# A change to a kernel

A Trainium2 kernel in raw Bass. Each change is traced through the code before it is run; then its result is given, and at the end why.

## The inputs

From the reference program:

~~~python
kernel_name = 'mk_adaln_d1_jaxref_r4_c7d84d'
~~~

The reference program's inputs, by name, type and shape:

~~~text
L0_attn_x: float32 [2, 2048, 256]
L0_attn_Wqkv: float32 [256, 256]
L0_attn_temp: float32 [16, 1]
L0_attn_Wout: float32 [256, 256]
L0_attn_bout: float32 [256]
L0_ffn_g1: float32 [256]
L0_ffn_g2: float32 [256]
L0_ffn_Wq: float32 [256, 256]
L0_ffn_Wkc: float32 [64, 256]
L0_ffn_Wvc: float32 [64, 256]
L0_ffn_Wo: float32 [256, 256]
L0_ffn_Wr: float32 [8, 256]
L0_ffn_expert_bias: float32 [8]
L0_ffn_sW1: float32 [256, 256]
L0_ffn_sW2: float32 [256, 256]
L0_ffn_sW3: float32 [256, 256]
L0_ffn_eW1: float32 [8, 256, 256]
L0_ffn_eW2: float32 [8, 256, 256]
L0_ffn_eW3: float32 [8, 256, 256]
L0_c: float32 [2, 256]
L0_wmod: float32 [256, 1536]
~~~

## The kernel

This version passes the check below. Parts that the changes do not touch are left out, as marked.

~~~python
from contextlib import ExitStack
import concourse.bass as bass
from concourse import mybir
ALU = mybir.AluOpType
ACT = mybir.ActivationFunctionType
F32 = mybir.dt.float32
F32R = mybir.dt.float32r
I32 = mybir.dt.int32
AX = mybir.AxisListType.X
P = 128
D = 256
NB = 2
NT = 16
S = 2048
# ... lines 15 to 21 stand in the diff
NTI = 39
NSTEP = 32
NGS = 8 * NSTEP
NG = 4
NXG = 4
# ... lines 27 to 60 left out
max_mm 0 0 0 1; max_mm 0 0 0 2; q_hi 0 0 1; q_lo 0 0 1; rsqrt2 6; max_mm 0 0 0 3; max_mm 0 0 1 0;
max_mm 0 0 1 1; squares 7; max_mm 0 0 1 2; q_mm 0 0 2; max_mm 0 0 1 3; max_mm 0 0 2 0; q_hi 0 0 2;
q_lo 0 0 2; max_mm 0 0 2 1; rsqrt2 7; max_mm 0 0 2 2; max_mm 0 0 2 3; q_mm 0 0 3; max_mm 0 0 3 0;
max_mm 0 0 3 1; q_hi 0 0 3; q_lo 0 0 3; max_mm 0 0 3 2; max_mm 0 0 3 3; max_mm 0 0 4 0; max_mm 0 0 4 1;
max_mm 0 0 4 2; max_mm 0 0 4 3; max_mm 0 0 5 0; max_mm 0 0 5 1; max_mm 0 0 5 2; max_mm 0 0 5 3;
max_mm 0 0 6 0; max_mm 0 0 6 1; max_mm 0 0 6 2; max_mm 0 0 6 3; max_mm 0 0 7 0; max_mm 0 0 7 1;
max_mm 0 0 7 2; max_mm 0 0 7 3; max_row 0 0; max_turn 0 0;
""")
# ... lines 69 to 75 stand in the diff
        self.n, self.turn, self.count = 0, 0, {"a": 0, "v": 0}
        self.bank, self.pe, self.out, self.prev, self.held = {}, {}, {}, {}, {}
    def add(self, job, ring):
        for k, reader in enumerate(READERS.get(job[0], "")):
            b = ring[self.turn % len(ring)]
            self.turn += 1
            self.n += 1
            self.count[reader] += 1
# ... lines 84 to 87 left out
def spread(todo, a, b):
    return [(a + (b - a) * i / len(todo), j) for i, j in enumerate(todo)]
def staged(n, names, *args):
    k = len(names)
    return [(name, *args, i - s) for i in range(n + k - 1) for s, name in enumerate(names) if 0 <= i - s < n]
def pairs(todo, n):
    return [tuple(todo[i:i + n]) for i in range(0, len(todo), n)]
def max_jobs(bh, half):
    return ([("max_mm", bh, half, i, c) for i in range(8) for c in range(4)]
# ... lines 97 to 104 stand in the diff
    return staged(NT, ("rl_scale", "rl_turn", "rl_mm"), b)
def route_jobs(b, n):
    return pairs([("choose", b)] * 20, n) + pairs([("count", b)] + [("place", b)] * 24, n)
def scatter_jobs(b):
    return [("scatter", b, i) for i in range(NT)]
# ... lines 110 to 114 left out
def flat(todo):
    return [x for j in todo for x in (j if isinstance(j[0], tuple) else [j])] if todo else []
def loop_order():
    slots = {(gs, part): [] for gs in range(NGS) for part in range(4)}
    later = max_jobs(0, 1)
    for bh in range(8):
        todo = spread(later, 0, 41)
        if bh < 7:
# ... lines 123 to 131 stand in the diff
        if bh == 1:
            todo += spread(nx[:NT], 44, 92)
        if bh == 2:
            todo += spread(nx[NT:], 2, 50) + spread([("k_mm", 1, c) for c in range(4)], 54, 92)
        if bh == 3:
            todo += spread([("v_mm", 1, c) for c in range(4)], 20, 80)
        if bh == 4:
            todo += spread(norm_jobs(0), 62, 92)
# ... lines 140 to 147 left out
        todo = sorted(todo, key=lambda x: x[0])
        for i in range(NSTEP):
            gs = bh * NSTEP + i
            for part in range(3):
                if part == 0 and gs + 1 < NGS and i == NSTEP - 1:
                    slots[gs, 3] += [j for _, j in todo]
                    todo = []
                while todo and todo[0][0] <= 3 * i + part:
                    slots[gs, part].append(todo.pop(0)[1])
    return {k: flat(v) for k, v in slots.items()}
TILES = ([(None, i) for i in range(NT)] + [(0, i) for i in range(NTI)] + [(1, i) for i in range(NTI)]
         + [(None, NT + i) for i in range(NT)])
# ... lines 160 to 166 stand in the diff
            (22, 1, route_jobs(1, 5) + scatter_jobs(1)),
            (NT + NTI + 3, 0.5, combine_jobs(0)),
            (NT + 2 * NTI + 1, 1, combine_jobs(1))]
    order, todo = {}, []
    for s in range(-2, NTL + 2):
        todo += [(n, list(made)) for at, n, made in side if at == s]
        order[s] = []
        for n, left in todo:
            for _ in range(min(int(n * (s + 1)) - int(n * s), len(left))):
# ... lines 176 to 185 stand in the diff
    def wait_ge(self, sem, value):
        if self.had.get(sem.num, 0) < value:
            self.engine.wait_ge(sem, value)
            self.had[sem.num] = value
def run(work, todo):
    for name, *args in todo:
# ... lines 192 to 196 left out
def _build(nc, ctx, I, out):
    named = {}
    def sem(name):
        if name not in named:
            named[name] = ctx.enter_context(nc.semaphore(name))
        return named[name]
    def sb(name, shape, dt=F32, c=None):
        return (c or ctx).enter_context(nc.sbuf_tensor(name, shape, dt))
    PS = ctx.enter_context(nc.psum_tensor("PS", [P, 8, 512], F32))
    ident = sb("ident", [P, P])
    X2 = sb("X2", [P, NB * NT, D])
# ... lines 208 to 256 left out
        hh = sb("hh", [P, 3, 2, P], F32R, c=c)
        hl = sb("hl", [P, 3, 2, P], F32R, c=c)
        yo = sb("yo", [P, 3, D], c=c)
        y12 = sb("y12", [P, NG, 2, D], c=c)
# ... lines 261 to 272 stand in the diff
    c1 = ExitStack()
    x = sb("x", [P, NB * NT, D], c=c1)
    rows = sb("rows", [P, NB, 3, D], c=c1)
    st = sb("st", [P, 4, 6], c=c1)
# ... lines 277 to 292 left out
    LB = sb("LB", [P, 2, NB, 16], c=c1)
# ... lines 294 to 304 left out
    piE = X2[:, NT:NT + 8, :].rearrange("p (r t) d -> p r t d", r=2)
    piT = X2[:, NT + 8:2 * NT, :].rearrange("p a d -> p (a d)").rearrange("p (r c n) -> p r c n", r=2, c=2)
    junk = sb("junk", [P, 512], c=c1)
    wmod = W[1][:, :, :, :].rearrange("p a c n -> p (a c n)")[:, 0:12 * D].rearrange("p (c n) -> p c n", c=2)
    c1.close()
    QA2 = sb("QA2", [P, S], F32R, c=c3)
    QB2 = sb("QB2", [P, S], F32R, c=c3)
    KA1 = sb("KA1", [P, S], F32R, c=c3)
# ... lines 313 to 326 stand in the diff
    wl = sb("wl", [P, NE, 2, 768], F32R)
    xhf = xh[:, :, :, :].bitcast(F32)
    hhf = hh[:, :, :, :].bitcast(F32)
    xo = nxT[:, 1, 1024:2048].rearrange("p (s d) -> p s d", d=D)
# ... lines 331 to 337 left out
    banks = Banks()
# ... lines 339 to 341 left out
    for gs in range(NGS):
# ... lines 343 to 346 left out
    banks.turn = 0
# ... lines 348 to 350 left out
    def out_of(w, key):
        reader, value = banks.out[key]
        w.wait_ge(sem("act_out" if reader == "a" else "dve_out"), value)
    def pe_of(w, key):
        w.wait_ge(sem("pe_use"), banks.pe[key])
    def front_done(w):
        w.wait_ge(sem("pe_use"), front["pe"])
        w.wait_ge(sem("act_out"), front["a"])
        w.wait_ge(sem("dve_out"), front["v"])
        w.wait_ge(sem("h2"), 8)
        w.wait_ge(sem("x2"), 8)
        w.wait_ge(sem("ql"), 8)
        w.wait_ge(sem("qd"), 8)
        w.wait_ge(sem("kb"), 4)
        w.wait_ge(sem("xp"), 8)
        w.wait_ge(sem("dotg"), 16)
        w.wait_ge(sem("d_spill0"), 16)
        w.wait_ge(sem("d_spill1"), 16)
    def attention_done(w):
        pe_of(w, ("proj", 7, NT - 1, 0))
# ... lines 371 to 378 stand in the diff
    def q_free(w, bh):
        if bh < 2:
            pe_of(w, ("oproj", 1, 7, 0))
        elif bh == 2:
            front_done(w)
        else:
            w.wait_ge(sem("qk"), NSTEP * (bh - 2))
    def k_free(w, b):
        if b == 0:
# ... lines 388 to 398 stand in the diff
            pe_of(w, ("nx_turn" if b < 2 else "rl_turn", b % 2, i, 0))
    shared = [s for s in range(NTL) if TILES[s][0] is None]
    routed = [s for s in range(NTL) if TILES[s][0] is not None]
    nth = {s: k for k, s in enumerate(shared)} | {s: k for k, s in enumerate(routed)}
# ... lines 403 to 405 left out
    def keys_free(w):
        w.wait_ge(sem("qk"), 4 * NSTEP)
# ... lines 408 to 416 left out
    def added(w, n):
        if added_by_pool(n):
            w.wait_ge(sem("add_g"), sum(added_by_pool(m) for m in range(n + 1)))
        else:
            w.wait_ge(sem("add_v"), sum(not added_by_pool(m) for m in range(n + 1)))
# ... lines 422 to 428 left out
    def _(sp):
        w = Once(sp)
        def load_x(g):
            b, i = divmod(g, 4)
            sp.dma_start(x[:, 4 * g:4 * g + 4, :], tokens(I["x"], b)[:, 4 * i:4 * i + 4, :]).then_inc(sem(f"d_x{g}"), 16)
        def spill(b):
            out_of(w, ("oproj", b, 7, 0))
            sp.dma_start(tokens(x1d, b), x[:, b * NT:b * NT + NT, :]).then_inc(sem(f"d_spill{b}"), 16)
        def max_turn(bh, half):
# ... lines 438 to 442 left out
        def load_w(ex):
# ... lines 444 to 447 left out
            sp.dma_start(wst[:, k % 2, :, :], I["wexp"].rearrange("e (c p) n -> e p c n", p=P)[ex]).then_inc(
# ... lines 449 to 453 left out
        def fetch(s):
# ... lines 455 to 464 left out
            sp.dma_start(xg[:, q, :], xbuf[g][i * P:i * P + P, :]).then_inc(sem(f"d_xg{q}"), 16)
        def gather(n):
# ... lines 467 to 473 left out
            sp.dma_start(xo[:, s, :], tokens(x1d, b)[:, i, :]).then_inc(sem(f"d_xo{s}"), 16)
        def finish(n):
            b, i = n // NT, n % NT
            added(w, n)
            sp.dma_start(tokens(out, b)[:, i, :], X2[:, n, :]).then_inc(sem("d_out"), 16)
        sp.dma_start(ident[:, :], I["ident"]).then_inc(sem("d_ident"), 16)
        sp.dma_start(cT[:, :, :], I["cT"].rearrange("(c p) b -> p c b", p=P)).then_inc(sem("d_c"), 16)
        load_x(0)
        wms = I["wmod"].rearrange("(c p) n -> p c n", p=P)
        sp.dma_start(wmod[:, :, 0:512], wms[:, :, 0:512]).then_inc(sem("d_wm0"), 16)
        load_x(1)
        load_x(2)
        sp.dma_start(wmod[:, :, 512:1536], wms[:, :, 512:1536]).then_inc(sem("d_wm1"), 16)
        for g in range(3, 8):
            load_x(g)
        work = {"spill": spill, "max_turn": max_turn, "load_w": load_w, "split_down": split_down, "gather": gather,
# ... lines 490 to 496 stand in the diff
            for n in range(NTI // 3):
                sp.dma_start(zv[n], bc(zero, 3, 1)).then_inc(sem("d_zero"), 16)
        for gs in range(NGS):
            for part in (3, 0, 1, 2):
# ... lines 501 to 508 left out
    def _(act):
# ... lines 510 to 539 left out
        def logits(b, g):
# ... lines 541 to 544 left out
            act.activation(lT[:, r, :], PS[0:16, k, :], ACT.Copy).then_inc(sem("act_out"), 1)
# ... lines 546 to 549 left out
        def spread_pi(b, g):
# ... lines 551 to 554 left out
            act.activation(piE[:, r, :, :].rearrange("p t (h d) -> p (t h) d", d=16),
                           bc(le[:, b, 4 * g:4 * g + 4, :].rearrange("p t h -> p (t h)"), 16, 2),
                           ACT.Copy).then_inc(sem("pi_e"), 1)
# ... lines 558 to 585 left out
        def nx_turn(b, i):
# ... lines 587 to 589 left out
            act.activation(nxT[:, :, i * P:i * P + P], PS[:, k, 0:256].rearrange("p (c n) -> p c n", c=2),
                           ACT.Copy).then_inc(sem("act_out"), 1)
        def k_mm(b, c):
            k, cols = banks.bank["k_mm", b, c, 0], slice(c * 512, c * 512 + 512)
            pe_of(w, ("k_mm", b, c, 0))
            k_free(w, b)
            act.activation(KA[b][:, cols], PS[:, k, :], ACT.Copy).then_inc(sem("ka"), 1)
# ... lines 597 to 604 stand in the diff
            pe_of(w, ("q_mm", b, pair, c, 0))
            if n:
                w.wait_ge(sem("ql"), 2 * n)
            act.activation(qst[:, :], PS[:, k, :], ACT.Copy).then_inc(sem("act_out"), 1)
        def q_hi(b, pair, c):
            cols = slice(c * 512, c * 512 + 512)
            out_of(w, ("q_mm", b, pair, c, 0))
            for j in range(2):
                bh, r = 4 * b + 2 * pair + j, slice(64 * j, 64 * j + 64)
                q_free(w, bh)
                act.activation(QA[bh % 3][r, cols], qst[r, :], ACT.Copy).then_inc(sem("qh"), 1)
        def exp(gs):
            bk = 2 * (gs % 2)
            w.wait_ge(sem("qk"), gs + 1)
# ... lines 619 to 625 stand in the diff
            if gs >= 3:
                w.wait_ge(sem("av"), 2 * (gs - 2))
            act.activation(PH[:, gs % 3, :], PT[:, gs % 2, :], ACT.Copy).then_inc(sem("pt_h"), 1)
        def o_out(gs, n):
            bh, i = divmod(gs, NSTEP)
# ... lines 631 to 641 stand in the diff
            pe_of(w, ("rl_turn", 0, NT - 1, 0) if b else ("nx_turn", 1, NT - 1, 0))
            if n:
                w.wait_ge(sem("norm"), n)
            act.activation(nx[:, 0, :], X2[:, n, :], ACT.Square, accum_out=ssq2[:, n:n + 1]).then_inc(sem("norm"), 1)
        def norm_root(b):
            ts = slice(b * NT, b * NT + NT)
            w.wait_ge(sem("norm"), NT * (b + 1))
            w.wait_ge(sem("nx"), NT * (b + 1))
            act.activation(rs2[:, ts], ssq2[:, ts], ACT.Sqrt, bias=eps[:, 1:2], scale=1.0 / D).then_inc(sem("norm_r"), 1)
        def rl_turn(b, i):
# ... lines 652 to 658 left out
            act.activation(xT[:, i % 2, :, :], PS[:, k, 0:256].rearrange("p (c n) -> p c n", c=2),
                           ACT.Copy).then_inc(sem("act_out"), 1)
# ... lines 661 to 680 left out
        def split_down(ex):
            k = order.index(ex)
            hi = wsh if ex == NE else wh[:, ex, :, :]
            act.activation(hi[:, :, 512:768], wst[:, k % 2, :, 512:768], ACT.Copy).then_inc(sem("w_hi"), 1)
        def fetch(s):
# ... lines 686 to 692 left out
            act.activation(xg[:, s % NXG, :], X2[:, i, :], ACT.Copy, scale=rs2[:, i:i + 1]).then_inc(sem("xg"), 1)
        def split_x(s):
# ... lines 695 to 698 left out
            act.activation(xh[:, s % 3, :, :], PS[:, 0, 0:256].rearrange("p (c n) -> p c n", c=2),
                           ACT.Copy).then_inc(sem("xh"), 1)
# ... lines 701 to 705 left out
        def split_h(s):
# ... lines 707 to 709 left out
            act.activation(hh[:, s % 3, :, :], PS[:, 1, 0:256].rearrange("p (c n) -> p c n", c=2),
                           ACT.Copy).then_inc(sem("hh"), 1)
        def down(s):
# ... lines 713 to 719 left out
            act.activation(yo[:, r, :], PS[:, 5 + s % 2, 0:256], ACT.Copy).then_inc(sem("yo"), 1)
            w.wait_ge(sem("yo"), k + 1)
            act.dma_start(ybuf[g][i * P:i * P + P, :], yo[:, r, :]).then_inc(sem(f"d_y{r}"), 16)
        act.dma_start(tri[:, :, :], I["tri"]).then_inc(sem("d_tri"), 16)
        act.dma_start(thr[:, :], I["thr"]).then_inc(sem("d_thr"), 16)
        act.dma_start(wr[:, :, :], I["wrT"].rearrange("(c p) n -> p c n", p=P)).then_inc(sem("d_wr"), 16)
        act.dma_start(ebB[:, :], I["ebias"].unsqueeze(0).to_broadcast([P, NE])).then_inc(sem("d_eb"), 16)
        act.dma_start(pri[:, :], I["pri"].unsqueeze(0).to_broadcast([P, NE])).then_inc(sem("d_pri"), 16)
        act.dma_start(g1c[:, :], I["g1"]).then_inc(sem("d_g1"), 16)
        act.dma_start(g2c[:, :], I["g2"]).then_inc(sem("d_g2"), 16)
        act.dma_start(wqkv[:, :, :], I["wqkvT"].rearrange("(c p) n -> p c n", p=P)).then_inc(sem("d_wq"), 16)
        act.dma_start(mask[:, :, :], I["mask"].rearrange("(c p) n -> p c n", p=P)).then_inc(sem("d_mk"), 16)
        act.dma_start(tempB[:, :], I["temp"].rearrange("h o -> o h").to_broadcast([P, 16])).then_inc(sem("d_tp"), 16)
        act.dma_start(wout[:, :, :], I["woutT"].rearrange("(c p) n -> p c n", p=P)).then_inc(sem("d_wo"), 16)
        act.dma_start(boutB[:, :], I["bout"].unsqueeze(0).to_broadcast([P, D])).then_inc(sem("d_bo"), 16)
        act.dma_start(wk[:, :, :], I["wkcT2"].rearrange("(c p) n -> p c n", p=P)).then_inc(sem("d_wk"), 16)
        act.dma_start(wv[:, :, :], I["wvcT"].rearrange("(c p) n -> p c n", p=P)).then_inc(sem("d_wv"), 16)
# ... lines 737 to 744 left out
        for gs in range(NGS):
# ... lines 746 to 771 left out
    def _(dve):
        w = Once(dve)
        own = sem("dve_own")
        made = [0]
        def mark(ins):
            ins.then_inc(own, 1)
            made[0] += 1
# ... lines 779 to 792 left out
            dve.tensor_scalar_add(modc[:, 1, :, :], pm[:, 1, :, :], 1.0).then_inc(sem("dve_out"), 1)
# ... lines 794 to 805 left out
                dve.tensor_copy(rows[:, b, 1, :], PS[:, k, D:512]).then_inc(sem("dve_out"), 1)
# ... lines 807 to 811 left out
                away(PS[:, k, D:512]).then_inc(sem("dve_out"), 1)
# ... lines 813 to 873 left out
        def turn_logits(b, g):
            k, ts = banks.bank["turn_logits", b, g, 0], slice(4 * g, 4 * g + 4)
            pl = PS[:, k, 0:64].rearrange("p (t h) -> p t h", h=16)
# ... lines 877 to 879 left out
            dve.tensor_tensor(le[:, b, ts, :], pl, bc(lm[:, b, ts, 0], 16, 2), ALU.subtract).then_inc(sem("dve_out"), 1)
        def softmax(b, g):
# ... lines 882 to 887 left out
            dve.tensor_tensor(le[:, b, ts, :], le[:, b, ts, :], bc(lm[:, b, ts, 2], 16, 2),
                              ALU.mult).then_inc(sem("pi"), 1)
# ... lines 890 to 922 left out
        def oproj(b, i):
# ... lines 924 to 926 left out
            dve.tensor_tensor(x[:, n:n + 2, :], PS[:, k, :].rearrange("p (t d) -> p t d", d=D), x[:, n:n + 2, :],
                              ALU.add).then_inc(sem("dve_out"), 1)
        def norm2(g):
# ... lines 930 to 933 left out
            dve.scalar_tensor_tensor(nm[:, ts], mv[:, ts, 0], -1.0, rs[:, ts], ALU.mult, ALU.mult).then_inc(sem("nm"), 1)
        def shift2(g):
            b, q = g // 4, (8 + g) % NXN
            w.wait_ge(sem("xn2"), g + 1)
            dve.tensor_tensor(xn[:, q, :, :], xn[:, q, :, :], bc(rows[:, b, 2, :], 4, 1), ALU.mult).then_inc(sem("sh2"), 1)
        def rsqrt2(g):
            ts = slice(4 * g, 4 * g + 4)
            w.wait_ge(sem("sq2"), g + 1)
            dve.reciprocal(rs2[:, ts], rs2[:, ts]).then_inc(sem("h2"), 1)
        def nx_scale(b, i):
# ... lines 944 to 946 left out
            dve.tensor_scalar(nx[:, n % NNX, :], X2[:, n, :], rs2[:, n:n + 1], None, ALU.mult).then_inc(sem("nx"), 1)
        def k_mm(b, c):
            k, cols = banks.bank["k_mm", b, c, 0], slice(c * 512, c * 512 + 512)
            w.wait_ge(sem("ka"), 4 * b + c + 1)
            dve.tensor_tensor(KA[b][64:128, cols], PS[64:128, k, :], KA[b][64:128, cols].bitcast(F32),
                              ALU.subtract).then_inc(sem("dve_out"), 1)
# ... lines 953 to 960 stand in the diff
                bh, r = 4 * b + 2 * pair + j, slice(64 * j, 64 * j + 64)
                w.wait_ge(sem("qh"), 2 * n + j + 1)
                q_free(w, bh)
                dve.tensor_tensor(QB[bh % 3][0:64, cols], qst[r, :], qaf[bh % 3][r, cols],
                                  ALU.subtract).then_inc(sem("ql"), 1)
        def max_mm(bh, half, i, c):
            k = banks.bank["max_mm", bh, half, i, c, 0]
            pe_of(w, ("max_mm", bh, half, i, c, 0))
            dve.tensor_reduce(mx[:, half, i, c:c + 1], PS[:, k, :], AX, ALU.max).then_inc(sem("dve_out"), 1)
        def max_row(bh, half):
            out_of(w, ("max_mm", bh, half, 7, 3, 0))
            dve.tensor_reduce(m16[:, half, :], mx[:, half, :, :], AX, ALU.max).then_inc(sem("m16"), 1)
        def max_turn(bh, half):
            k = banks.bank["max_turn", bh, half, 0]
            pe_of(w, ("max_turn", bh, half, 0))
# ... lines 976 to 998 stand in the diff
            dve.reciprocal(rs2[:, ts], rs2[:, ts]).then_inc(sem("rs"), 1)
        def rl_scale(b, i):
            n = b * NT + i
            w.wait_ge(sem("rs"), b + 1)
            nx_free(w, NB * NT + n)
            dve.tensor_scalar(nx[:, (NB * NT + n) % NNX, :], X2[:, n, :], rs2[:, n:n + 1], None,
                              ALU.mult).then_inc(sem("nx"), 1)
        def rl_mm(b, i):
# ... lines 1007 to 1011 left out
            dve.tensor_tensor(r_l[:, i, :], PS[:, k, 0:NE], ebB[:, :], ALU.add).then_inc(sem("dve_out"), 1)
        def b8(ap):
            return bc(ap, NE, 2)
        def chooser(b):
# ... lines 1016 to 1019 left out
            dve.tensor_tensor(r_l[:, :, :], r_l[:, :, :], b8(rm[:, 0, :]), ALU.subtract).then_inc(sem("r_sub"), 1)
# ... lines 1021 to 1052 left out
            dve.tensor_tensor(r_M[:, :, :], oh1[:, :, :].rearrange("p t e -> p e t"),
                              oh2[:, :, :].rearrange("p t e -> p e t"), ALU.add).then_inc(sem("r_M"), 1)
            dve.tensor_tensor(rm[:, 5, :], rm[:, 3, :], rm[:, 2, :], ALU.subtract).then_inc(sem("r_gap"), 1)
# ... lines 1056 to 1063 left out
            dve.tensor_tensor(gate[:, b, 1, :], rm[:, 5, :], gate[:, b, 0, :], ALU.mult).then_inc(sem("gate"), 1)
            yield
        def count(b):
            k = banks.bank["count", b, 0]
            pe_of(w, ("count", b, 0))
            dve.tensor_copy(r_pt[:, :, :, :].rearrange("p a e t -> p (a e t)"), PS[:, k, 0:256]).then_inc(sem("dve_out"), 1)
# ... lines 1070 to 1135 left out
        def scatter(b, i):
# ... lines 1137 to 1141 left out
            dve.tensor_scalar(sx[:, r, :], X2[:, n, :], rs2[:, n:n + 1], None, ALU.mult).then_inc(sem("sx"), 1)
        def split_up(ex, dc):
# ... lines 1144 to 1147 left out
            dve.scalar_tensor_tensor(lo[:, dc, 0:512], wst[:, k % 2, dc, 0:512], g2c[:, dc:dc + 1],
                                     hi[:, dc, 0:512].bitcast(F32), ALU.mult, ALU.subtract).then_inc(sem("w_lo"), 1)
        def split_down(ex):
# ... lines 1151 to 1153 left out
            dve.tensor_tensor(lo[:, :, 512:768], wst[:, k % 2, :, 512:768], hi[:, :, 512:768].bitcast(F32),
                              ALU.subtract).then_inc(sem("w_lo"), 1)
        def split_x(s):
# ... lines 1157 to 1160 left out
            dve.tensor_tensor(xl[:, s % 3, :, :], PS[:, 0, 0:256].rearrange("p (c n) -> p c n", c=2), xhf[:, s % 3, :, :],
                              ALU.subtract).then_inc(sem("xl"), 1)
        def up(s):
# ... lines 1164 to 1166 left out
            dve.tensor_tensor(hg[:, s % 2, :], PS[:, 3 + s % 2, 256:512], sg[:, s % 2, :], ALU.mult).then_inc(sem("hg"), 1)
        def split_h(s):
# ... lines 1169 to 1171 left out
            dve.tensor_tensor(hl[:, s % 3, :, :], PS[:, 1, 0:256].rearrange("p (c n) -> p c n", c=2), hhf[:, s % 3, :, :],
                              ALU.subtract).then_inc(sem("hl"), 1)
        def down(s):
# ... lines 1175 to 1180 left out
            dve.tensor_tensor(X2[:, i, :], PS[:, 5 + s % 2, 0:256], X2[:, i, :], ALU.add).then_inc(sem("ys"), 1)
        def finish(n):
# ... lines 1183 to 1188 left out
            dve.scalar_tensor_tensor(X2[:, n, :], y12[:, s, 1, :], gate[:, b, 1, i:i + 1], X2[:, n, :], ALU.mult,
                                     ALU.add).then_inc(sem("comb"), 1)
            w.wait_ge(sem("comb"), n + 1)
            dve.tensor_tensor(X2[:, n, :], X2[:, n, :], gb[:, b, :], ALU.mult).then_inc(sem("gated"), 1)
            if not added_by_pool(n):
                w.wait_ge(sem("gated"), n + 1)
                w.wait_ge(sem(f"d_xo{s}"), 16 * (n // NG + 1))
                dve.tensor_tensor(X2[:, n, :], X2[:, n, :], xo[:, s, :], ALU.add).then_inc(sem("add_v"), 1)
# ... lines 1197 to 1200 left out
        for dc in range(2):
            ins = dve.tensor_scalar(wr[:, dc, :], wr[:, dc, :], g2c[:, dc:dc + 1], None, ALU.mult)
        ins.then_inc(sem("wr"), 1)
        work = {"silu": silu, "mod_cols": mod_cols, "mod_rows": mod_rows, "stats": stats, "norm1": norm1,
# ... lines 1205 to 1217 stand in the diff
                run(work, LOOP[gs, part])
        for s in range(-2, NTL + 2):
            if 0 <= s + 2 < NTL:
                split_x(s + 2)
# ... lines 1222 to 1230 left out
    def _(pool):
        w = Once(pool)
        had = []
        def after_last(name):
            if had:
                w.wait_ge(sem(had[-1]), had.count(had[-1]))
            had.append(name)
        def add_bias(g):
# ... lines 1239 to 1242 left out
            pool.tensor_tensor(x[:, 4 * g:4 * g + 4, :], x[:, 4 * g:4 * g + 4, :], bc(gab[:, b, :], 4, 1),
                               ALU.add).then_inc(sem("xp"), 1)
        def dots(b, g):
            r, cols = g % 2, slice(g * 512, g * 512 + 512)
            for oc in range(2):
# ... lines 1248 to 1251 left out
                pool.tensor_tensor(wT[b][:, oc, cols], wT[b][:, oc, cols], piT[:, r, oc, :],
                                   ALU.mult).then_inc(sem("dotg"), 1)
        def shift2(g):
# ... lines 1255 to 1263 left out
            pool.tensor_tensor(X2[:, ts, :], xn[:, q, :, :], bc(rows[:, b, 1, :], 4, 1), ALU.add).then_inc(sem("x2"), 1)
# ... lines 1265 to 1268 left out
        def k_mm(b, c):
# ... lines 1270 to 1272 left out
            after_last("kb")
            pool.tensor_copy(KB[b][0:64, cols], KA[b][0:64, cols]).then_inc(sem("kb"), 1)
        def q_hi(b, pair, c):
            cols, n = slice(c * 512, c * 512 + 512), 4 * (2 * b + pair) + c
            for j in range(2):
                bh, r, o = 4 * b + 2 * pair + j, slice(64 * j, 64 * j + 64), slice(64 - 64 * j, 128 - 64 * j)
                w.wait_ge(sem("qh"), 2 * n + j + 1)
# ... lines 1280 to 1291 stand in the diff
            w.wait_ge(sem("slot"), 2 * b + 2)
            w.wait_ge(sem("d_zero"), 16 * 26)
            for j in range(2):
                pool.indirect_dma_start(
# ... lines 1296 to 1308 left out
        def finish(n):
            if added_by_pool(n):
                s = n % NG
                w.wait_ge(sem("gated"), n + 1)
                w.wait_ge(sem(f"d_xo{s}"), 16 * (n // NG + 1))
                after_last("add_g")
                pool.tensor_tensor(X2[:, n, :], X2[:, n, :], xo[:, s, :], ALU.add).then_inc(sem("add_g"), 1)
# ... lines 1316 to 1331 stand in the diff
                run(work, LOOP[gs, part])
        for s in range(-2, NTL + 3):
            run(work, TAIL[s])
    @block.tensor
    def _(pe):
        w = Once(pe)
        regs = {}
        def bank(*key):
            if banks.prev[key]:
                reader, value = banks.prev[key]
                w.wait_ge(sem("act_out" if reader == "a" else "dve_out"), value)
            return banks.bank[key]
        def mod_cols():
# ... lines 1345 to 1347 left out
            for i in range(2):
                for j in range(2):
                    for c in range(2):
                        mm = pe.matmul(PS[:, k, (i * 2 + j) * 2:(i * 2 + j) * 2 + 2],
                                       wmod[:, c, i * D + j * P:i * D + j * P + P], sil[:, c, :],
                                       start=(c == 0), stop=(c == 1))
            mm.then_inc(sem("pe_use"), 1)
        def mod_rows(b, n):
# ... lines 1356 to 1359 left out
            for c in range(2):
                mm = pe.matmul(PS[:, k, :], silB[:, c, b, :], wmod[:, c, 2 * D + n * 512:2 * D + n * 512 + 512],
                               start=(c == 0), stop=(c == 1))
            mm.then_inc(sem("pe_use"), 1)
        def turn(g):
            w.wait_ge(sem("d_ident"), 16)
            w.wait_ge(sem("xn1"), g + 1)
            for dc in range(2):
                k = bank("turn", g, dc)
                for i in range(4):
                    mm = pe.transpose(PS[:, k, i * P:i * P + P], xn[:, g % NXN, i, dc * P:dc * P + P], ident[:, :])
                mm.then_inc(sem("pe_use"), 1)
        def project(g):
            w.wait_ge(sem("d_wq"), 16)
            out_of(w, ("turn", g, 1))
            for oc in range(2):
                k = bank("project", g, oc)
                for dc in range(2):
                    mm = pe.matmul(PS[:, k, :], wqkv[:, dc, oc * P:oc * P + P], hT[:, g % 2, dc, :], start=(dc == 0),
                                   stop=(dc == 1))
                mm.then_inc(sem("pe_use"), 1)
        def logits(b, g):
            w.wait_ge(sem("lb"), b + 1)
            k = bank("logits", b, g, 0)
            for oc in range(2):
                mm = pe.matmul(PS[0:16, k, :], LB[:, oc, b, :], w2T[b][:, oc, g * 512:g * 512 + 512], start=(oc == 0),
                               stop=(oc == 1))
            mm.then_inc(sem("pe_use"), 1)
        def turn_logits(b, g):
            out_of(w, ("logits", b, g, 0))
            k = bank("turn_logits", b, g, 0)
            for i in range(4):
                mm = pe.transpose(PS[:, k, i * 16:i * 16 + 16], lT[:, g % 2, i * P:i * P + P], ident[0:16, 0:16])
            mm.then_inc(sem("pe_use"), 1)
        def turn_pi(b, g):
            w.wait_ge(sem("pi_e"), 4 * b + g + 1)
            for oc in range(2):
                k = bank("turn_pi", b, g, oc)
                for i in range(4):
                    mm = pe.transpose(PS[:, k, i * P:i * P + P], piE[:, g % 2, i, oc * P:oc * P + P], ident[:, :])
                mm.then_inc(sem("pe_use"), 1)
        def oproj(b, i):
# ... lines 1402 to 1404 left out
            for j in range(2):
                n = (2 * i + j) * P
                for oc in range(2):
                    mm = pe.matmul(PS[:, k, j * D:j * D + D], wT[b][:, oc, n:n + P], wouts[:, oc, b, :], start=(oc == 0),
                                   stop=(oc == 1))
            mm.then_inc(sem("pe_use"), 1)
        def nx_turn(b, i):
# ... lines 1412 to 1414 left out
            for dc in range(2):
                mm = pe.transpose(PS[:, k, dc * P:dc * P + P], nx[:, n % NNX, dc * P:dc * P + P], ident[:, :])
            mm.then_inc(sem("pe_use"), 1)
        def k_mm(b, c):
# ... lines 1419 to 1421 left out
            for dc in range(2):
                mm = pe.matmul(PS[:, k, :], wk[:, dc, :], nxT[:, dc, c * 512:c * 512 + 512], start=(dc == 0), stop=(dc == 1))
            mm.then_inc(sem("pe_use"), 1)
        def v_mm(b, c):
# ... lines 1426 to 1428 left out
            for i in range(4):
                for dc in range(2):
                    mm = pe.matmul(PS[:, k, i * 64:i * 64 + 64], nxT[:, dc, (4 * c + i) * P:(4 * c + i + 1) * P], wv[:, dc, :],
                                   start=(dc == 0), stop=(dc == 1))
            mm.then_inc(sem("pe_use"), 1)
        def q_mm(b, pair, c):
# ... lines 1435 to 1437 left out
            for dc in range(2):
                mm = pe.matmul(PS[:, k, :], wqp[:, dc, pair * P:pair * P + P], nxT[:, dc, c * 512:c * 512 + 512],
                               start=(dc == 0), stop=(dc == 1))
            mm.then_inc(sem("pe_use"), 1)
        def q_dup(bh, c):
            w.wait_ge(sem("qd"), 8 * (bh // 2) + 2 * c + bh % 2 + 1)
        def max_mm(bh, half, i, c):
# ... lines 1445 to 1447 left out
            k = bank("max_mm", bh, half, i, c, 0)
            q0 = (8 * half + i) * P
            pe.matmul(PS[:, k, :], QA[bh % 3][:, q0:q0 + P], KA[b][:, c * 512:c * 512 + 512], start=True,
                      stop=True).then_inc(sem("pe_use"), 1)
        def max_turn(bh, half):
            w.wait_ge(sem("m16"), 2 * bh + half + 1)
            k = bank("max_turn", bh, half, 0)
# ... lines 1455 to 1465 stand in the diff
            qc, kc = divmod(i, 16)
            bk = 2 * (gs % 2)
            w.wait_ge(sem(f"d_m{qc}"), 16 * (bh + 1))
            for c in range(2):
                q_dup(bh, 2 * qc + c)
                w.wait_ge(sem("ql"), 8 * (bh // 2) + 2 * (2 * qc + c) + bh % 2 + 1)
            out_of(w, ("k_mm", b, kc // 4, 0))
            w.wait_ge(sem("kb"), 4 * b + kc // 4 + 1)
            w.wait_ge(sem("neg"), b + 1)
            if gs >= 2:
                w.wait_ge(sem("pt"), gs - 1)
            for n in range(2):
                q0 = qc * 1024 + n * 512
                pe.matmul(PS[:, bk + n, :], KA[b][:, kc * P:kc * P + P], QA[qs][:, q0:q0 + 512], start=True, stop=False)
            for n in range(2):
                q0 = qc * 1024 + n * 512
                mm = pe.matmul(PS[:, bk + n, :], KB[b][0:65, kc * P:kc * P + P], QB[qs][0:65, q0:q0 + 512], start=False,
                               stop=True)
            mm.then_inc(sem("qk"), 1)
        def av(gs, n):
# ... lines 1486 to 1500 stand in the diff
            k = bank("rl_turn", b, i, 0)
            for dc in range(2):
                mm = pe.transpose(PS[:, k, dc * P:dc * P + P], nx[:, n % NNX, dc * P:dc * P + P], ident[:, :])
            mm.then_inc(sem("pe_use"), 1)
        def rl_mm(b, i):
            w.wait_ge(sem("wr"), 1)
            out_of(w, ("rl_turn", b, i, 0))
            k = bank("rl_mm", b, i, 0)
            for dc in range(2):
                mm = pe.matmul(PS[:, k, 0:NE], xT[:, i % 2, dc, :], wr[:, dc, :], start=(dc == 0), stop=(dc == 1))
            mm.then_inc(sem("pe_use"), 1)
        def count(b):
# ... lines 1513 to 1517 left out
            pe.matmul(PS[:, k, 128:256], tri[:, 1, :], m, start=True, stop=True).then_inc(sem("pe_use"), 1)
        def split_x(s):
# ... lines 1520 to 1526 left out
            for dc in range(2):
                mm = pe.transpose(PS[:, 0, dc * P:dc * P + P], xg[:, q, dc * P:dc * P + P], ident[:, :])
            mm.then_inc(sem("tx"), 1)
# ... lines 1530 to 1533 left out
        def up(s):
# ... lines 1535 to 1539 left out
            for dc in range(2):
                for part, a in ((0, xh), (0, xl), (1, xh)):
                    mm = pe.matmul(PS[:, k, :], a[:, r, dc, :], wsel(part, ex, dc, 0, 512), start=(n == 0), stop=(n == 5))
                    n += 1
            mm.then_inc(sem("up"), 1)
# ... lines 1545 to 1548 left out
        def split_h(s):
# ... lines 1550 to 1552 left out
            for dc in range(2):
                mm = pe.transpose(PS[:, 1, dc * P:dc * P + P], hg[:, s % 2, dc * P:dc * P + P], ident[:, :])
            mm.then_inc(sem("th"), 1)
        def down(s):
# ... lines 1557 to 1563 left out
            for fc in range(2):
                for a, part in ((hh, 0), (hh, 1), (hl, 0)):
                    mm = pe.matmul(PS[:, k, 0:256], a[:, r, fc, :], wsel(part, ex, fc, 512, 768), start=(n == 0),
                                   stop=(n == 5))
                    n += 1
# ... lines 1569 to 1576 stand in the diff
        for gs in range(NGS):
            for part in range(3):
                if part == 0 and gs + 1 < NGS:
                    run(work, LOOP[gs, 3])
                    qk(gs + 1)
                if part and gs >= 1:
                    av(gs - 1, part - 1)
# ... lines 1584 to 1586 left out
        w.wait_ge(sem("pt"), NGS)
        w.wait_ge(sem("o"), 32)
        w.wait_ge(sem("act_out"), loop["a"])
        w.wait_ge(sem("dve_out"), loop["v"])
# ... lines 1591 to 1601 left out
def kernel(**inputs):
# ... lines 1603 to 1610 left out
    woa = np.zeros((65, 4, 257), np.float32)
# ... lines 1612 to 1630 left out
    I, feeds = {}, {}
    for n, v in arrays.items():
        v = np.ascontiguousarray(v)
        feeds["in_" + n] = v
        I[n] = nc.dram_tensor("in_" + n, v.shape, mybir.dt.from_np(v.dtype), kind="ExternalInput").ap()
# ... lines 1636 to 1639 left out
~~~

## The check

Each version is built for the chip and then run in the instruction-level simulator with its race detector on. The run must end, and the outputs must be finite and agree with the reference within bounds. A version can fail by a data race, a semaphore race, a deadlock, NaN or inf, wrong values, a read of memory that it has not written, or a refusal by the build. The simulator fills memory that was never written with NaN and refuses most reads of bytes that still belong to an earlier tile.

## Change 1, to the kernel above

~~~diff
--- before.py
+++ after.py
@@ -15,7 +15,6 @@
 NE = 8
 EPS_LN = 1e-5
 EPS_RMS = 1e-6
-POOL_EVERY = 4
 NNX = 3
 NSX = 3
 NXN = 3
@@ -69,7 +68,7 @@
 READERS = {
     "mod_cols": "v", "mod_rows": "v", "turn": "aa", "project": "va", "logits": "a", "turn_logits": "v",
     "turn_pi": "aa", "oproj": "v", "nx_turn": "a", "k_mm": "v", "v_mm": "v", "q_mm": "a", "max_mm": "v",
-    "max_turn": "v", "proj": "v", "rl_turn": "a", "rl_mm": "v", "count": "v",
+    "max_turn": "v", "z_mm": "v", "proj": "v", "rl_turn": "a", "rl_mm": "v", "count": "v",
 }
 class Banks:
     def __init__(self):
@@ -97,8 +96,8 @@
             + [("max_row", bh, half), ("rest",), ("rest",), ("max_turn", bh, half)])
 def q_jobs(b, pair):
     return [(n, b, pair, c) for c in range(4) for n in ("q_mm", "q_hi", "q_lo")]
-def proj_jobs(bh):
-    return [("proj", bh, i) for i in range(NT)]
+def proj_jobs(bh, qc):
+    return [("proj", bh, 8 * qc + i) for i in range(8)]
 def norm_jobs(b):
     return [("norm", b, i) for i in range(NT)] + [("norm_root", b)]
 def rlog_jobs(b):
@@ -123,9 +122,9 @@
             later = max_jobs(bh + 1, 1)
             todo += spread(max_jobs(bh + 1, 0), 42, 88) + spread(later[:5], 90, 95.9)
             later = later[5:]
+        todo += [(50, ("z_mm", bh, 0))] + spread(proj_jobs(bh, 0), 53, 92)
         if bh > 0:
-            m, e = (30, 60) if bh == 4 else (49, 92)
-            todo += spread(proj_jobs(bh - 1)[:8], 4, m) + spread(proj_jobs(bh - 1)[8:], m + 1, e)
+            todo += [(3, ("z_mm", bh - 1, 1))] + spread(proj_jobs(bh - 1, 1), 5, 46)
         if bh in (1, 3, 5):
             todo += spread(q_jobs((bh + 1) // 4, (bh + 1) // 2 % 2), 0, 40)
         nx = staged(NT, ("nx_scale", "nx_turn"), 1)
@@ -160,7 +159,7 @@
 NTL = len(TILES)
 def tail_order():
     norm = norm_jobs(1)
-    last = [x for j, p in enumerate(proj_jobs(7)) for x in (p, norm[j])] + [norm[NT]]
+    last = [("z_mm", 7, 1)] + [x for j, p in enumerate(proj_jobs(7, 1)) for x in (norm[j], p, norm[8 + j])] + [norm[NT]]
     side = [(-2, 9, last),
             (2, 2, [j for ex in range(NE) for j in split_jobs(ex)]),
             (2, 2.5, rlog_jobs(1)),
@@ -176,10 +175,6 @@
                 order[s].append(left.pop(0))
     order[NTL + 2] = [j for _, left in todo for j in left]
     return {s: flat(v) for s, v in order.items()}
-def by_pool(gs):
-    return gs % POOL_EVERY == POOL_EVERY - 1 and gs < 7 * NSTEP + 20
-def lows(gs, pool):
-    return sum(by_pool(g) == pool for g in range(gs + 1))
 class Once:
     def __init__(self, engine):
         self.engine, self.had = engine, {}
@@ -261,12 +256,12 @@
     W.append(sb("w1", [P, 2, 2, S]))
     wT, w2T = [w[:, 0, :, :] for w in W], [w[:, 1, :, :] for w in W]
     c3 = ExitStack()
-    VH = sb("VH", [P, NB * NT, 65], F32R, c=c3)
-    VL = sb("VL", [P, NB * NT, 65], F32R, c=c3)
+    V = sb("V", [P, NB * NT, 2, 64], F32R, c=c3)
     mx = sb("mx", [P, 2, 8, 4], c=c3)
     m16 = sb("m16", [P, 2, 8], c=c3)
     mT = sb("mT", [8, 2, P], F32R, c=c3)
-    rz = sb("rz", [P, 2, 1], c=c3)
+    rz = sb("rz", [P, 2, 8], c=c3)
+    ones = sb("ones", [P, 1], c=c3)
     wk = sb("wk", [P, 2, P], c=c3)
     wv = sb("wv", [P, 2, 64], c=c3)
     wqp = sb("wqp", [P, 2, D], c=c3)
@@ -313,14 +308,15 @@
     KB1 = sb("KB1", [P, S], F32R, c=c3)
     PT = sb("PT", [P, 2, 1024], c=c3)
     PH = sb("PH", [P, 3, 1024], F32R, c=c3)
-    PL = sb("PL", [P, 3, 1024], F32R, c=c3)
-    O = sb("O", [65, S], c=c3)
-    woa = sb("woa", [65, 4, 257], c=c3)
+    PL = sb("PL", [P, 2, 1024], F32R, c=c3)
+    Z = sb("Z", [P, 2, 1024], c=c3)
+    O = sb("O", [P, 1024], c=c3)
+    woa = sb("woa", [P, 4, D], c=c3)
     QA = [Q01[0][:, :], Q01[1][:, :], QA2[:, :]]
     QB = [Q01[2][:, :], Q01[3][:, :], QB2[:, :]]
     KA, KB = [KA0[:, :], KA1[:, :]], [KB0[:, :], KB1[:, :]]
     qaf = [q.bitcast(F32) for q in QA]
-    vhf = VH[:, :, :].bitcast(F32)
+    vf = V[:, :, :, :].bitcast(F32)
     phf = PH[:, :, :].bitcast(F32)
     c3.close()
     wh = sb("wh", [P, NE, 2, 768], F32R)
@@ -371,8 +367,8 @@
         out_of(w, ("proj", 7, NT - 1, 0))
         w.wait_ge(sem("pt_h"), NGS)
         w.wait_ge(sem("o"), 32)
-        w.wait_ge(sem("pl_v"), lows(NGS - 1, False))
-        w.wait_ge(sem("pl_g"), lows(NGS - 1, True))
+        w.wait_ge(sem("pl"), NGS)
+        w.wait_ge(sem("z"), NGS)
         w.wait_ge(sem("av"), 2 * NGS)
     def experts_free(w):
         w.wait_ge(sem("qk"), NGS)
@@ -388,11 +384,6 @@
             pe_of(w, ("oproj", 0, 7, 0))
         else:
             front_done(w)
-    def low_done(w, gs):
-        if by_pool(gs):
-            w.wait_ge(sem("pl_g"), lows(gs, True))
-        else:
-            w.wait_ge(sem("pl_v"), lows(gs, False))
     def nx_free(w, n):
         if n >= NNX:
             b, i = divmod(n - NNX, NT)
@@ -490,7 +481,8 @@
                 "finish": finish}
         run(work, FRONT)
         front_done(w)
-        sp.dma_start(woa[:, :, :], I["woA"]).then_inc(sem("d_woa"), 16)
+        for a in (0, 64):
+            sp.dma_start(woa[a:a + 64, :, :], I["woA"][0:64, :, 0:D]).then_inc(sem("d_woa"), 16)
         w.wait_ge(sem("zero"), 1)
         for b in range(NB):
             zv = xbuf[b].rearrange("(n p a) d -> n p a d", p=P, a=3)
@@ -597,8 +589,7 @@
         def v_mm(b, c):
             k, n = banks.bank["v_mm", b, c, 0], b * NT + 4 * c
             pe_of(w, ("v_mm", b, c, 0))
-            w.wait_ge(sem("ones"), 2)
-            act.activation(VH[:, n:n + 4, 0:64], PS[:, k, 0:256].rearrange("p (t d) -> p t d", d=64),
+            act.activation(V[:, n:n + 4, 0, :], PS[:, k, 0:256].rearrange("p (t d) -> p t d", d=64),
                            ACT.Copy).then_inc(sem("vh"), 1)
         def q_mm(b, pair, c):
             k, n = banks.bank["q_mm", b, pair, c, 0], 4 * (2 * b + pair) + c
@@ -619,7 +610,8 @@
             if gs == 0:
                 front_done(w)
             if gs >= 2:
-                low_done(w, gs - 2)
+                w.wait_ge(sem("pl"), gs - 1)
+                w.wait_ge(sem("z"), gs - 1)
             act.activation(PT[:, gs % 2, :], PS[:, bk:bk + 2, :].rearrange("p a n -> p (a n)"), ACT.Exp,
                            scale=0.125).then_inc(sem("pt"), 1)
             w.wait_ge(sem("pt"), gs + 1)
@@ -631,11 +623,12 @@
             qc, kc = divmod(i, 16)
             if kc < 15:
                 return
-            q0 = qc * 1024 + n * 512
             w.wait_ge(sem("av"), 2 * gs + n + 1)
-            if bh:
-                pe_of(w, ("proj", bh - 1, 8 * qc + 7, 0))
-            act.activation(O[:, q0:q0 + 512], PS[0:65, 4 + n, :], ACT.Copy).then_inc(sem("o"), 1)
+            if qc:
+                pe_of(w, ("proj", bh, 7, 0))
+            elif bh:
+                pe_of(w, ("proj", bh - 1, 15, 0))
+            act.activation(O[:, n * 512:n * 512 + 512], PS[:, 4 + n, :], ACT.Copy).then_inc(sem("o"), 1)
         def norm(b, i):
             n = b * NT + i
             out_of(w, ("proj", 4 * b + 3, i, 0))
@@ -953,8 +946,8 @@
         def v_mm(b, c):
             k, n = banks.bank["v_mm", b, c, 0], b * NT + 4 * c
             w.wait_ge(sem("vh"), 4 * b + c + 1)
-            dve.tensor_tensor(VL[:, n:n + 4, 0:64], PS[:, k, 0:256].rearrange("p (t d) -> p t d", d=64),
-                              vhf[:, n:n + 4, 0:64], ALU.subtract).then_inc(sem("dve_out"), 1)
+            dve.tensor_tensor(V[:, n:n + 4, 1, :], PS[:, k, 0:256].rearrange("p (t d) -> p t d", d=64),
+                              vf[:, n:n + 4, 0, :], ALU.subtract).then_inc(sem("dve_out"), 1)
         def q_lo(b, pair, c):
             cols, n = slice(c * 512, c * 512 + 512), 4 * (2 * b + pair) + c
             for j in range(2):
@@ -976,23 +969,28 @@
             if bh:
                 w.wait_ge(sem(f"d_m{half}"), 16 * bh)
             dve.tensor_copy(mT[:, half, :], PS[0:8, k, 0:P]).then_inc(sem("dve_out"), 1)
+        def z_mm(bh, qc):
+            k = banks.bank["z_mm", bh, qc, 0]
+            pe_of(w, ("z_mm", bh, qc, 0))
+            if bh:
+                out_of(w, ("proj", bh - 1, 8 * qc + 7, 0))
+            dve.reciprocal(rz[:, qc, :], PS[:, k, 0:8]).then_inc(sem("dve_out"), 1)
         def proj(bh, i):
-            b, s, k = bh // 4, i % 2, banks.bank["proj", bh, i, 0]
-            n = b * NT + i
+            b, k = bh // 4, banks.bank["proj", bh, i, 0]
+            n, qc = b * NT + i, i // 8
             pe_of(w, ("proj", bh, i, 0))
-            mark(dve.reciprocal(rz[:, s, :], PS[:, k, 256:257]))
-            w.wait_ge(own, made[0])
+            out_of(w, ("z_mm", bh, qc, 0))
             if bh % 4:
                 out_of(w, ("proj", bh - 1, i, 0))
-            dve.scalar_tensor_tensor(X2[:, n, :], PS[:, k, 0:256], rz[:, s, :], X2[:, n, :], ALU.mult,
+            dve.scalar_tensor_tensor(X2[:, n, :], PS[:, k, 0:256], rz[:, qc, i % 8:i % 8 + 1], X2[:, n, :], ALU.mult,
                                      ALU.add).then_inc(sem("dve_out"), 1)
         def low(gs):
             w.wait_ge(sem("pt_h"), gs + 1)
             if gs == 0:
                 front_done(w)
-            if gs >= 3:
-                w.wait_ge(sem("av"), 2 * (gs - 2))
-            dve.tensor_tensor(PL[:, gs % 3, :], PT[:, gs % 2, :], phf[:, gs % 3, :], ALU.subtract).then_inc(sem("pl_v"), 1)
+            if gs >= 2:
+                w.wait_ge(sem("av"), 2 * (gs - 1))
+            dve.tensor_tensor(PL[:, gs % 2, :], PT[:, gs % 2, :], phf[:, gs % 3, :], ALU.subtract).then_inc(sem("pl"), 1)
         def norm_root(b):
             ts = slice(b * NT, b * NT + NT)
             w.wait_ge(sem("norm_r"), b + 1)
@@ -1205,13 +1203,12 @@
                 "project": project, "fold_g1": fold_g1, "scales": scales, "turn_logits": turn_logits,
                 "softmax": softmax, "dots": dots, "fold": fold, "oproj": oproj, "norm2": norm2, "shift2": shift2,
                 "rsqrt2": rsqrt2, "nx_scale": nx_scale, "k_mm": k_mm, "v_mm": v_mm, "q_lo": q_lo, "max_mm": max_mm,
-                "max_row": max_row, "max_turn": max_turn, "proj": proj, "norm_root": norm_root,
+                "max_row": max_row, "max_turn": max_turn, "z_mm": z_mm, "proj": proj, "norm_root": norm_root,
                 "rl_scale": rl_scale, "rl_mm": rl_mm, "choose": choose, "count": count, "place": place,
                 "scatter": scatter, "split_up": split_up, "split_down": split_down, "finish": finish}
         run(work, FRONT)
         for gs in range(NGS):
-            if not by_pool(gs):
-                low(gs)
+            low(gs)
             for part in range(3):
                 if part == 0:
                     run(work, LOOP[gs, 3])
@@ -1280,12 +1277,19 @@
                 q_free(w, bh)
                 after_last("qd")
                 pool.tensor_copy(QA[bh % 3][o, cols], QA[bh % 3][r, cols]).then_inc(sem("qd"), 1)
-        def low(gs):
-            w.wait_ge(sem("pt_h"), gs + 1)
-            if gs >= 3:
-                w.wait_ge(sem("av"), 2 * (gs - 2))
-            after_last("pl_g")
-            pool.tensor_tensor(PL[:, gs % 3, :], PT[:, gs % 2, :], phf[:, gs % 3, :], ALU.subtract).then_inc(sem("pl_g"), 1)
+        def total(gs):
+            g, kc = divmod(gs, 16)
+            w.wait_ge(sem("pt"), gs + 1)
+            if kc == 0:
+                if g == 0:
+                    front_done(w)
+                if g >= 2:
+                    pe_of(w, ("z_mm", *divmod(g - 2, 2), 0))
+                after_last("z")
+                pool.tensor_copy(Z[:, g % 2, :], PT[:, gs % 2, :]).then_inc(sem("z"), 1)
+            else:
+                after_last("z")
+                pool.tensor_tensor(Z[:, g % 2, :], Z[:, g % 2, :], PT[:, gs % 2, :], ALU.add).then_inc(sem("z"), 1)
         def scatter(b, i):
             n, r = b * NT + i, (b * NT + i) % NSX
             w.wait_ge(sem("sx"), n + 1)
@@ -1316,16 +1320,13 @@
         after_last("zero")
         pool.memset(zero, 0.0).then_inc(sem("zero"), 1)
         after_last("ones")
-        pool.memset(VH[:, :, 64:65].bitcast(F32), 1.0).then_inc(sem("ones"), 1)
-        after_last("ones")
-        pool.memset(VL[:, :, 64:65].bitcast(F32), 0.0).then_inc(sem("ones"), 1)
+        pool.memset(ones[:, :], 1.0).then_inc(sem("ones"), 1)
         work = {"add_bias": add_bias, "dots": dots, "shift2": shift2, "minus_one": minus_one, "k_mm": k_mm,
                 "q_hi": q_hi, "scatter": scatter, "gather": gather, "finish": finish}
         run(work, FRONT)
         minus_one(1)
         for gs in range(NGS):
-            if by_pool(gs):
-                low(gs)
+            total(gs)
             for part in range(3):
                 if part == 0:
                     run(work, LOOP[gs, 3])
@@ -1455,11 +1456,19 @@
             pe.transpose(PS[0:8, k, 0:P], m16[:, half, :], ident[:, :]).then_inc(sem("pe_use"), 1)
         def proj(bh, i):
             qc, n = divmod(i, 8)
-            w.wait_ge(sem("d_woa"), 16)
+            w.wait_ge(sem("d_woa"), 32)
+            q0 = n * P
             w.wait_ge(sem("o"), 4 * bh + 2 * qc + n // 4 + 1)
             k = bank("proj", bh, i, 0)
-            pe.matmul(PS[:, k, 0:257], O[0:65, i * P:i * P + P], woa[0:65, bh % 4, :], start=True,
+            pe.matmul(PS[:, k, 0:D], O[:, q0:q0 + P], woa[:, bh % 4, :], start=True,
                       stop=True).then_inc(sem("pe_use"), 1)
+        def z_mm(bh, qc):
+            w.wait_ge(sem("ones"), 1)
+            w.wait_ge(sem("z"), 16 * (2 * bh + qc + 1))
+            k = bank("z_mm", bh, qc, 0)
+            for i in range(8):
+                mm = pe.matmul(PS[:, k, i:i + 1], Z[:, qc, i * P:i * P + P], ones[:, :], start=True, stop=True)
+            mm.then_inc(sem("pe_use"), 1)
         def qk(gs):
             bh, i = divmod(gs, NSTEP)
             b, qs = bh // 4, bh % 3
@@ -1486,15 +1495,20 @@
             bh, i = divmod(gs, NSTEP)
             b = bh // 4
             qc, kc = divmod(i, 16)
-            r, t, c = gs % 3, b * NT + kc, slice(n * 512, n * 512 + 512)
+            t, c = b * NT + kc, slice(n * 512, n * 512 + 512)
             w.wait_ge(sem("pt_h"), gs + 1)
-            low_done(w, gs)
+            w.wait_ge(sem("pl"), gs + 1)
             out_of(w, ("v_mm", b, kc // 4, 0))
             if kc == 0 and gs:
                 w.wait_ge(sem("o"), 4 * bh + 2 * qc + n - 1)
-            pe.matmul(PS[0:65, 4 + n, :], VH[:, t, :], PH[:, r, c], start=(kc == 0), stop=False)
-            pe.matmul(PS[0:65, 4 + n, :], VL[:, t, :], PH[:, r, c], start=False, stop=False)
-            pe.matmul(PS[0:65, 4 + n, :], VH[:, t, :], PL[:, r, c], start=False, stop=(kc == 15)).then_inc(sem("av"), 1)
+            if kc < 15:
+                pe.matmul(PS[:, 4 + n, :], V[:, t, :, :].rearrange("p a d -> p (a d)"), PH[:, gs % 3, c], start=(kc == 0),
+                          stop=False)
+                pe.matmul(PS[0:64, 4 + n, :], V[:, t, 0, :], PL[:, gs % 2, c], start=False, stop=False).then_inc(sem("av"), 1)
+            else:
+                pe.matmul(PS[0:64, 4 + n, :], V[:, t, 0, :], PL[:, gs % 2, c], start=False, stop=False)
+                pe.matmul(PS[:, 4 + n, :], V[:, t, :, :].rearrange("p a d -> p (a d)"), PH[:, gs % 3, c], start=False,
+                          stop=True).then_inc(sem("av"), 1)
         def rl_turn(b, i):
             n = NB * NT + b * NT + i
             w.wait_ge(sem("nx"), n + 1)
@@ -1569,8 +1583,8 @@
             mm.then_inc(sem("down"), 1)
         work = {"mod_cols": mod_cols, "mod_rows": mod_rows, "turn": turn, "project": project, "logits": logits,
                 "turn_logits": turn_logits, "turn_pi": turn_pi, "oproj": oproj, "nx_turn": nx_turn, "k_mm": k_mm,
-                "v_mm": v_mm, "q_mm": q_mm, "max_mm": max_mm, "max_turn": max_turn, "proj": proj,
-                "rl_turn": rl_turn, "rl_mm": rl_mm, "count": count}
+                "v_mm": v_mm, "q_mm": q_mm, "max_mm": max_mm, "max_turn": max_turn, "z_mm": z_mm,
+                "proj": proj, "rl_turn": rl_turn, "rl_mm": rl_mm, "count": count}
         run(work, FRONT)
         front_done(w)
         qk(0)
~~~

### Trace

1. Hunks in order.
- POOL_EVERY, `by_pool` and `lows` go.
- `READERS` gains `"z_mm": "v"`.
- `proj_jobs` takes a half `qc`. The loop slots put z_mm/proj of half 0 at 50 and 53 to 92, and half 1 of the previous head at 3 and 5 to 46.
- `tail_order` rebuilds `last`, with norm jobs reordered around the projections.
- SBUF: VH and VL become V [P,32,2,64]; rz becomes [P,2,8]; `ones` and Z are new; PL goes from 3 slots to 2; O becomes [P,1024]; woa becomes [P,4,256].
- `attention_done` and exp wait on `pl` and `z`. `low_done` is removed.
- woa arrives by two DMAs.
- ACT: v_mm and o_out change. DVE: v_mm, z_mm, proj and low change. Pool: low becomes total, and the memsets become one. PE: proj, z_mm and av change.

2. Space. V is 16384 bytes against 16640 for VH+VL (-256). rz is +56, `ones` +4, PL -4096, Z +8192, O 8192 to 4096 (-4096), woa 4112 to 4096 (-16). The net is about -212 bytes, so the allocation does not grow.

3. First writes of the new names.
- `ones` and V are allocated ahead of c1, so they do not lie over `x` or `rows`. `pool.memset(ones[:, :], 1.0)` increments `ones`, and PE z_mm waits `ones` >= 1.
- Z lies over c1 bytes. Its first write is total(0), which calls `front_done(w)` because kc == 0 and g == 0.
- PL is first written by low(0), which also calls it.
- woa is written on SP after `front_done`.
- O is written on ACT after exp(0) called it.
- The two woa DMAs add 16 each, and proj waits 32, the full total, so neither DMA can be passed early.

4. Mathematics of av. For kc < 15 the first matmul writes 128 rows: V high times PH in rows 0-63, V low times PH in rows 64-127. The second adds V high times PL in rows 0-63. At kc == 0 the `start` matmul covers all 128 partitions, so it clears the bits in the bank for all four quadrants. The Trainium skill's PSUM page says a later matmul without that flag adds where the bit is set, and the two shapes both land on set bits. At kc == 15 the order is swapped, and the last matmul covers all rows. With woa holding the same 64 rows twice, the K = 128 projection sums both halves. The contents of row 64 of woA are in lines left out; the printed code no longer uses that row.

5. Denominators. For g = 0, total(0) copies PT slot 0 into Z[:,0], and total(1) to total(15) add, each behind `after_last("z")`. z is then 16, and z_mm(0,0) waits 16*(0+0+1) = 16. Its eight one-column matmuls have both start and stop, so clearing the bank's bits does not disturb finished columns: bits are cleared, not data. Is Z overwritten too early? g = 2 waits `pe_of` z_mm(0,0), which PE runs at step 16 of head 0; g = 3 waits z_mm(0,1), run at step 1 of head 1. Both come before those totals, so no cycle arises there. PT slot reuse: exp(gs) waits `pl` and `z` >= gs-1, meaning low(gs-2) and total(gs-2) are finished.

6. PL with two slots. low(gs) waits av >= 2*(gs-1), that is both halves of av(gs-2), the last reader of the slot. For gs = 2 this is 2; for gs = 255 it is 508. PH keeps three slots, and its writer waits 2*(gs-2), covering gs-3.

7. O with one half. o_out for qc = 1 waits `proj(bh,7)` on PE. That job sits at 53+39*7/8 = 87.1, so step 29 part 1, ahead of the o_out that follows step 31. For qc = 0 of head bh the wait is `proj(bh-1,15)`, at 5+41*7/8 = 40.9, step 13 part 2, before step 16. The av wait `o` >= 4*bh+2*qc+n-1 at kc == 0 asks only for earlier o_out calls. Nothing circular appears.

8. DVE z_mm and proj. z_mm increments `dve_out` once, matching the single "v" reader. proj waits `out_of` z_mm before reading rz, and z_mm waits the last proj of the previous head before overwriting rz. One PSUM tensor input is used in each. These hold.

9. Earlier proj(0,0..7) now writes X2[0..7] during head 0. The DVE passed `front_done` in low(0), which waits `x2` >= 8 and the front's ACT and PE counts, so X2 for batch 0 is complete and its front readers are done.

10. Tail order. `proj_jobs(7, 1)` yields proj(7,8) to proj(7,15). The comprehension gives `(norm[j], p, norm[8 + j])`, hence: z_mm(7,1), norm(1,0), proj(7,8), norm(1,8), norm(1,1), proj(7,9), norm(1,9), and so on. Does anything in norm depend on index order? ACT norm sets `n = b * NT + i`, then executes:
`if n: w.wait_ge(sem("norm"), n)`
and increments norm by 1 after the Square.

11. Running it by hand. Batch 0 norms run in index order in head 4: before norm(0,i) the value is i, and it ends at 16. In the tail norm(1,0) has n = 16, waits 16, and raises it to 17. The next norm job on ACT is norm(1,8): n = 24, so it waits norm >= 24. `Once` has recorded 16, so the wait is issued. The semaphore stands at 17. The only printed increment of `norm` is `.then_inc(sem("norm"), 1)` on that same ACT Square, and the remaining ones, norm(1,1) onward, sit behind the wait in ACT's own stream.

12. Can the order be rescued? `tail_order` pops `left.pop(0)` in list order; with rate 9 at s = -2 the first nine jobs are z_mm, norm(1,0), proj(7,8), norm(1,8), norm(1,1), proj(7,9), norm(1,9), norm(1,2), proj(7,10). `run` takes jobs in sequence. The old list placed norm[j] with j ascending, so its values matched n; the new list breaks that match. ACT therefore stays at norm >= 24 for ever, `norm_root(1)` with its wait of 32 never runs, and the tail cannot finish.

13. Weighing. The attention loop's buffers, counts and accumulation close. The certain fault on every schedule is the self-wait of norm(1,8) on ACT at 17 against 24, met in the first tail slot. No earlier race or refusal showed in the printed lines. The forecast is a hang.

Verdict before the run: it deadlocks (chance of passing: 4 in 100).

### Result

The version deadlocked.

~~~text
DeadlockException: Deadlock detected!
simulate(): machine quiescent with 24 timeline(s) still parked — deadlock:
  core 0 I-10064: parked on SemWait { wait: SyncWait { sync_type: semaphore, id: 223, ant_name: Some("sx"), wait_mode: sem_ge_imm, wait_value: Some(17), wait_reg: None }, receive_overhead_ns: 8 }
  core 0 I-152: parked on SemWait { wait: SyncWait { sync_type: semaphore, id: 132, ant_name: Some("w_lo"), wait_mode: sem_ge_imm, wait_value: Some(6), wait_reg: None }, receive_overhead_ns: 0 }
  core 0 I-15604: parked on SemWait { wait: SyncWait { sync_type: semaphore, id: 112, ant_name: Some("dve_out"), wait_mode: sem_ge_imm, wait_value: Some(738), wait_reg: None }, receive_overhead_ns: 29 }
  core 0 I-2883: parked on SemWait { wait: SyncWait { sync_type: semaphore, id: 186, ant_name: Some("norm"), wait_mode: sem_ge_imm, wait_value: Some(24), wait_reg: None }, receive_overhead_ns: 8 }
  core 0 I-7313: parked on SemWait { wait: SyncWait { sync_type: semaphore, id: 196, ant_name: Some("xh"), wait_mode: sem_ge_imm, wait_value: Some(2), wait_reg: None }, receive_overhead_ns: 7 }
[cut]
~~~

## Trying a fix

Steps 10 and 11 found this fault. The printed part of the message shows it on `norm`: wait value 24 is norm(1,8) with n = 24, while the count stands at 17. The list built in `tail_order` must give ACT its norm jobs in ascending index order.

~~~diff
--- before.py
+++ after.py
@@ -160,5 +160,5 @@
 def tail_order():
     norm = norm_jobs(1)
-    last = [("z_mm", 7, 1)] + [x for j, p in enumerate(proj_jobs(7, 1)) for x in (norm[j], p, norm[8 + j])] + [norm[NT]]
+    last = [("z_mm", 7, 1)] + [x for j, p in enumerate(proj_jobs(7, 1)) for x in (norm[j], p)] + norm[8:]
     side = [(-2, 9, last),
             (2, 2, [j for ex in range(NE) for j in split_jobs(ex)]),
~~~

norm(1,0) to norm(1,7) now alternate with proj(7,8) to proj(7,15), and `norm[8:]` adds the other eight and `norm_root`. Each n then equals the count already reached, from 16 to 31, and `norm_root` finds 32. The list still holds 26 jobs, and no projection moves later. No space or semaphore total changes. The remaining risk is a tail fault or wrong values hidden by the hang, such as a needed row 64 of woA in left-out lines. Chance of passing: 82 in 100.

The patched version passed the check.

The run confirms the order cure: it passed in the simulator, and the patched version was not run on a chip. The patch cures the fault. It gives up only the alternation of the second eight norms with the projections; the half-size `O`, `z_mm` and `total` all stay. The doubt about row 64 of woA was a guess at left-out lines, and the pass answers it within the check's bounds.

## Why change 1 failed

ACT's `norm` derives its wait from its own index, `n = b * NT + i`, and only earlier norm jobs in ACT's own stream meet it, so they must run in rising index. Before the change, `(p, norm[j])` kept j rising, which protected the wait.

On a chip (not run) the same wait could never be met. The Trainium skill's page on debugging hangs lists unsatisfiable semaphore waits as a cause, so the chip would hang too.

The trace in hindsight. The forecast was right, and steps 10 to 12 decided it. The nine jobs of the first tail slot recount correctly.

Step 8 is false where it says DVE z_mm waits "the last proj of the previous head". The code waits for `("proj", bh - 1, 8 * qc + 7, 0)`, which is proj 7 for half 0 and proj 15 only for half 1. The closing still holds, since each half has its own rz row.

Step 9's "front readers are done" rests on left-out lines. The first result settles the norm wait. The patched version's pass answers the remaining doubts for the simulator, not for the chip.

To carry over. When a job list is reordered, check each job whose semaphore wait is computed from its own index and met only by earlier jobs on the same engine: enough of those jobs must still come first to reach the count. Where each wait asks for the job's own index, as here, that means rising index.
